# A change to a kernel

A Trainium2 kernel in raw Bass. Each change is traced through the code before it is run; then its result is given, and at the end why.

## The inputs

From the reference program:

~~~python
kernel_name = 'mk_adaln_ffn_d2_seqx_r8_81d26d'
~~~

The reference program's inputs, by name, type and shape:

~~~text
x: float32 [8, 128, 512]
itok_B_0_23: int32 [8]
itok_B_0_15: int32 [8]
L0_cond_W: float32 [512, 512]
L0_cond_b: float32 [512]
L0_cond_lora_As: float32 [32, 512, 16]
L0_cond_lora_Bs: float32 [32, 16, 512]
L0_ffn_A: float32 [4, 16, 512]
L0_ffn_B: float32 [4, 512, 16]
L0_ffn_Wr: float32 [4, 512]
L1_cond_weight: float32 [16, 512, 512]
L1_ffn_W_base: float32 [512, 512]
L1_ffn_b_base: float32 [512]
L1_ffn_W_gate: float32 [8, 512]
L1_ffn_A: float32 [8, 16, 512]
L1_ffn_B: float32 [8, 512, 16]
~~~

## The kernel

This version passes the check below. Parts that the changes do not touch are left out, as marked.

~~~python
import concourse.bass as bass
from concourse import mybir
from contextlib import ExitStack
def adaln_ffn_kernel(nc, xT_dram, xn_dram, head_dram, lora_dram, up0_dram, cond1_dram,
                     mix1_dram, up1_dram, bias1_dram, sidx_dram, slots_dram, out_dram):
    fp32 = mybir.dt.float32
    fp32r = mybir.dt.float32r
    i32 = mybir.dt.int32
    ALU = mybir.AluOpType
    ACT = mybir.ActivationFunctionType
    AX = mybir.AxisListType
    P = 128
    NB, T, D = out_dram.shape
    K = D // P
    E0 = 4
    E1 = 8
    R = 16
    U0 = E0 * R
    Q0 = E0 + U0
    Q1 = E1 + E1 * R
    M1 = Q1 + D
    OA = D // 2
    CA = Q1 + OA
    CB = D - OA
    NP = NB // 2
    NR = NB - 2
    WARM = 2
    LORA_SCALE = 2.0
    FFN0_SCALE = 4.0
    ctx = ExitStack()
    with ctx:
        def sb(name, shape, dt=fp32):
            return ctx.enter_context(nc.sbuf_tensor(name, shape, dt))
        def sem(name):
            return ctx.enter_context(nc.semaphore(name))
        xT = sb("xT", [P, NB, K, T])
        xn = sb("xn", [T, NB, D])
        C_BIAS = K * Q0
        C_ID = C_BIAS + K
        C_LOW0 = C_ID + P
        C_LOW1 = C_LOW0 + E0 * E0
        C_MINE = C_LOW1 + E1 * E1
        C_BASE = C_MINE + NB
# ... lines 44 to 46 left out
        ident = head[:, C_ID:C_LOW0]
# ... lines 48 to 51 left out
        sidx = sb("sidx", [P, 2], i32)
# ... lines 53 to 58 left out
        BROW = (2 * R, 0)
# ... lines 60 to 70 left out
        up0b = sb("up0b", [2 * U0, D], fp32r)
        biasf = sb("biasf", [2 * U0, D])
        mix1f = sb("mix1f", [P, K * M1])
        mix1h = sb("mix1h", [P, K * M1], fp32r)
        mix1l = sb("mix1l", [P, K * M1], fp32r)
        up1f = sb("up1f", [E1 * R, D])
        up1h = sb("up1h", [E1 * R, D], fp32r)
        up1l = sb("up1l", [E1 * R, D], fp32r)
        cond1f = [sb(f"cond1f{s}", [P, K, D]) for s in range(3)]
# ... lines 80 to 86 left out
        hw1 = [sb(f"hw1{s}", [T, E1 * R]) for s in range(2)]
        hw1Th = [sb(f"hw1Th{s}", [E1 * R, T], fp32r) for s in range(2)]
        hw1Tl = [sb(f"hw1Tl{s}", [E1 * R, T], fp32r) for s in range(2)]
        out_sb = [sb(f"out_sb{s}", [T, D]) for s in range(2)]
        def route_tiles(tag, nb, e):
            return {n: sb(f"{n}{tag}", [T, nb] + s) for n, s in dict(
                lg=[e], top=[1], low=[e], ex=[e], gt=[e, e], eq=[e, e], eqm=[e, e], ahead=[e, e],
                rank=[e], w=[e], total=[1], inv=[1], gate=[e]).items()}
        UNIT = [(0, 2), (2, NB)]
        r0 = [route_tiles(f"_0{u}", b1 - b0, E0) for u, (b0, b1) in enumerate(UNIT)]
        r1 = route_tiles("_1", 1, E1)
        def mix_part(t, part):
            at = t[:, 0:K * CA] if part == 0 else t[:, K * CA:K * M1]
            return at.rearrange("p (k n) -> p k n", k=K)
        bank = [ctx.enter_context(nc.psum_tensor(f"bank{i}", [P, 512], fp32)) for i in range(8)]
# ... lines 102 to 109 left out
        h0T_ps = bank[1][:, 0:T]
        hw0T_ps = [bank[3], bank[4], bank[7]]
        HWU = [(0, 2), (2, 6), (6, NB)]
        delta0_ps = [[bank[2], bank[3]], [bank[3], bank[7]], [bank[3], bank[7]], [bank[3], bank[3]]]
        y_ps = [bank[2] if b == 1 else bank[0] for b in range(NB)]
        yT_ps = bank[1]
        hw1T_ps = bank[2]
        outA_ps = [bank[5][:, 0:CA], bank[6][:, 0:CA]]
        outB_ps = [bank[4][:, 0:CB], bank[7][:, 0:CB]]
        sidx_in = sem("sidx_in")
        slots_in = sem("slots_in")
        idx_ready = sem("idx_ready")
        lora_in = sem("lora_in")
        HEAD = [(0, C_BASE + D), (C_BASE + D, C_BASE + 3 * D), (C_BASE + 3 * D, C_BASE + 4 * D)]
# ... lines 124 to 127 left out
        mix1_in = [sem(f"mix1_in{c}") for c in range(2)]
        up1_in = sem("up1_in")
        bias1_in = sem("bias1_in")
        cond1_in = [sem(f"cond1_in{s}") for s in range(3)]
        warm_zero = sem("warm_zero")
        pads_set = sem("pads_set")
# ... lines 134 to 157 left out
        hw0Tb_ready = sem("hw0Tb_ready")
# ... lines 159 to 161 left out
        bias1_hi = sem("bias1_hi")
        bias1_lo = sem("bias1_lo")
        delta0_done = sem("delta0_done")
        x1T_ready = sem("x1T_ready")
        mix1_hi = sem("mix1_hi")
        mix1_lo = [sem(f"mix1_lo{c}") for c in range(2)]
        up1_hi = sem("up1_hi")
        up1_lo = sem("up1_lo")
        cond1_hi = sem("cond1_hi")
        cond1_lo = sem("cond1_lo")
        x1_hi = sem("x1_hi")
        x1_lo = sem("x1_lo")
        yTf_ready = sem("yTf_ready")
        y_done = sem("y_done")
        y_ready = sem("y_ready")
# ... lines 177 to 184 left out
        hw1T_done = sem("hw1T_done")
        hw1T_hi = sem("hw1T_hi")
        hw1T_lo = sem("hw1T_lo")
        out_done = sem("out_done")
        out_ready = sem("out_ready")
        stored_last = [sem(f"stored_last{c}") for c in range(2)]
        stored = [sem(f"stored{s}") for s in range(2)]
        block = ctx.enter_context(nc.Block())
        @block.sync
        def _(sp):
            for c, (c0, c1) in enumerate(HEAD):
                sp.dma_start(head[:, c0:c1], head_dram[:, c0:c1]).then_inc(head_in[c], 16)
            def load_x(j):
                sp.dma_start(xT[:, 2 * j:2 * j + 2], xT_dram[:, 2 * j:2 * j + 2]).then_inc(x_in[j], 16)
            def load_xn(j):
                sp.dma_start(xn[:, 2 * j:2 * j + 2], xn_dram[:, 2 * j:2 * j + 2]).then_inc(xn_in[j], 16)
            def load_cond(b):
                s = sp.value_load(slots[0:1, b:b + 1], min_val=0, max_val=cond1_dram.shape[0] - 1)
                if b in (3, 4, 5):
                    sp.wait_ge(y_done, b - 2)
                elif b >= 6:
                    sp.wait_ge(cond1_lo, 2 * (b - 5))
                sp.dma_start(cond1f[b % 3][:], cond1_dram[bass.ds(s, 1)].rearrange("s p k n -> p (s k) n")
                             ).then_inc(cond1_in[b % 3], 16)
            def load_mix(c):
                cols = slice(0, K * CA) if c == 0 else slice(K * CA, K * M1)
                sp.dma_start(mix1f[:, cols], mix1_dram[:, cols]).then_inc(mix1_in[c], 16)
            load_x(0)
            sp.wait_ge(slots_in, 16)
            sp.wait_ge(idx_ready, 1)
            load_x(1)
            load_x(2)
            load_x(3)
            sp.dma_start(up0f[:], up0_dram).then_inc(up0_in, 16)
            load_cond(0)
            load_cond(1)
            load_mix(0)
            load_mix(1)
            load_cond(2)
            sp.dma_start(up1f[:], up1_dram).then_inc(up1_in, 16)
            sp.wait_ge(pads_set, 7)
            for row in (U0, U0 + 32):
                sp.dma_start(biasf[row:row + 1], bias1_dram).then_inc(bias1_in, 16)
            load_xn(0)
            load_cond(3)
            load_xn(1)
            load_cond(4)
            load_xn(2)
            load_cond(5)
            load_xn(3)
            load_cond(6)
            load_cond(7)
            sp.wait_ge(out_ready, 2 * NB - 1)
            sp.dma_start(out_dram[NB - 1, :, 0:OA], out_sb[1][:, 0:OA]).then_inc(stored_last[0], 16)
        @block.gpsimd
        def _(pool):
            TT = nc.gpsimd.tensor_tensor
            pool.wait_ge(idx_ready, 1)
            nc.gpsimd.indirect_dma_start(lora[:], None, lora_dram, bass.IndirectOffsetOnAxis(ap=idx[:, 0:1], axis=0)
                                         ).then_inc(lora_in, 16)
            for u in range(2):
                nc.gpsimd.memset(h0[u][:], 0.0).then_inc(pads_set, 1)
            pool.wait_ge(pads_set, 2)
            for u in range(2):
                nc.gpsimd.memset(h0[u][:, BROW[u] // R, 0:1], 1.0).then_inc(pads_set, 1)
            pool.wait_ge(pads_set, 4)
            nc.gpsimd.memset(biasf[U0:2 * U0], 0.0).then_inc(pads_set, 1)
            nc.gpsimd.memset(up0l[U0:2 * U0].bitcast(fp32), 0.0).then_inc(pads_set, 1)
            nc.gpsimd.memset(hw0Tb[U0:2 * U0].bitcast(fp32), 1.0).then_inc(pads_set, 1)
            pool.wait_ge(pads_set, 7)
            pool.wait_ge(up0_hi, 1)
            TT(up0l[0:U0], up0f[0:U0], up0h[0:U0].bitcast(fp32), ALU.subtract).then_inc(up0_lo, 1)
            TT(up0b[0:U0], up0f[0:U0], up0h[0:U0].bitcast(fp32), ALU.subtract).then_inc(up0b_lo, 1)
            pool.wait_ge(up0_lo, 1)
            pool.wait_ge(up0b_lo, 1)
            pool.wait_ge(hw0_ready, 6)
            for c in range(2):
                pool.wait_ge(mix1_hi, c + 1)
                half = slice(c * K // 2 * CA, (c + 1) * K // 2 * CA)
                TT(mix1l[:, half], mix1f[:, half], mix1h[:, half].bitcast(fp32), ALU.subtract).then_inc(mix1_lo[0], 1)
            pool.wait_ge(mix1_lo[0], 2)
            pool.wait_ge(hw0T_hi, 3)
            nc.gpsimd.tensor_copy(hw0Tb[0:U0], hw0T[0:U0]).then_inc(hw0Tb_ready, 1)
            pool.wait_ge(hw0Tb_ready, 1)
            pool.wait_ge(bias1_hi, 1)
            at = slice(U0 + 32, 2 * U0)
            TT(up0b[at], biasf[at], up0b[at].bitcast(fp32), ALU.subtract).then_inc(bias1_lo, 1)
            pool.wait_ge(bias1_lo, 1)
            pool.wait_ge(up1_hi, 1)
            TT(up1l[:], up1f[:], up1h[:].bitcast(fp32), ALU.subtract).then_inc(up1_lo, 1)
        @block.scalar
        def _(act):
            copy = nc.scalar.copy
            act.dma_start(sidx[:], sidx_dram).then_inc(sidx_in, 16)
            act.dma_start(slots[:], slots_dram).then_inc(slots_in, 16)
            def left_fold(c):
                src = fold_ps[c].rearrange("p k (a q) -> p k a q", a=1)
                ks = slice(2 * c, 2 * c + 2)
                act.wait_ge(fold_done, c + 1)
                copy(left[:, ks, 0:1, R:R + Q0], src).then_inc(left_first[c], 1)
                copy(left[:, ks, 1:NP, R:R + Q0], src.to_broadcast([P, 2, NP - 1, Q0])).then_inc(left_rest[c], 1)
            def h0_copy(u):
                b0, b1 = UNIT[u]
                act.wait_ge(x0_done, u + 1)
                act.wait_ge(pads_set, 4)
                for p in range(2):
                    copy(h0[u][:, b0 + p:b1:2], q0_ps[u][:, :, p * (R + 2 * Q0):p * (R + 2 * Q0) + R]
                         ).then_inc(h0_ready, 1)
            def h0T_copy(u):
                act.wait_ge(h0T_done, u + 1)
                copy(h0T[u][:], h0T_ps).then_inc(h0T_ready, 1)
            act.wait_ge(loraAT_done, 1)
            aT = loraAT_ps[:].rearrange("p (k j c r) -> p k j c r", k=K, j=NP, c=2)
            copy(left[:, :, :, 0:R], aT[:, :, :, 0]).then_inc(leftA_ready, 1)
            copy(left[:, :, :, R + Q0:], aT[:, :, :, 1]).then_inc(leftA_ready, 1)
            act.wait_ge(loraBT_done, 1)
            copy(loraBT[:], loraBT_ps[:].rearrange("p (k t) -> p k t", k=K)).then_inc(loraBT_ready, 1)
            left_fold(0)
            h0_copy(0)
            h0T_copy(0)
            act.wait_ge(up0_in, 16)
            copy(up0h[:], up0f[:]).then_inc(up0_hi, 1)
            def cond_hi(b, half):
                p = b % 2
                if half == 0:
                    act.wait_ge(cond1_in[b % 3], 16 * (b // 3 + 1))
                    if b >= 5:
                        act.wait_ge(y_done, b - 1)
                ks = slice(half * K // 2, (half + 1) * K // 2)
                copy(cond1h[p][:, ks], cond1f[b % 3][:, ks]).then_inc(cond1_hi, 1)
            def x_hi(b):
                p = b % 2
                act.wait_ge(x1T_ready, 4 + 2 * (b // 2))
                if b >= 5:
                    act.wait_ge(y_done, b - 1)
                copy(x1h[p][:], xT[:, b]).then_inc(x1_hi, 1)
            def exp0(u):
                act.wait_ge(low0_ready, u + 1)
                nc.scalar.activation(r0[u]["ex"][:], r0[u]["low"][:], ACT.Exp).then_inc(ex0_ready, 1)
            def hw0T_copy(c):
                b0, b1 = HWU[c]
                act.wait_ge(hw0T_done, c + 1)
                copy(hw0T[:, b0:b1], hw0T_ps[c][:, 0:(b1 - b0) * T].rearrange("p (b t) -> p b t", b=b1 - b0)
                     ).then_inc(hw0T_hi, 1)
            def mix_hi(cols):
                copy(mix1h[:, cols], mix1f[:, cols]).then_inc(mix1_hi, 1)
            def y_copy(b):
                act.wait_ge(y_done, b + 1)
                if b >= 2:
                    act.wait_ge(yT_done, b - 1)
                copy(y_sb[b % 2][:], y_ps[b][:]).then_inc(y_ready, 1)
            def yT_hi_copy(b):
                act.wait_ge(yT_done, b + 1)
                if b >= 3:
                    act.wait_ge(out_done, b - 1)
                copy(yTh[b % 2][:], yT_ps[:].rearrange("p (k t) -> p k t", k=K)).then_inc(yT_hi, 1)
            def yT_copy(b):
                act.wait_ge(yT_done, b + 1)
                copy(yTf, yT_ps[:].rearrange("p (k t) -> p k t", k=K)).then_inc(yTf_ready, 1)
            def exp1(b):
                act.wait_ge(low1_ready, b + 1)
                nc.scalar.activation(r1["ex"][:], r1["low"][:], ACT.Exp).then_inc(ex1_ready, 1)
            def hwT_hi(b):
                act.wait_ge(hw1T_done, b + 1)
                copy(hw1Th[b % 2][:], hw1T_ps[:, 0:T]).then_inc(hw1T_hi, 1)
            def store(b):
                act.wait_ge(out_ready, 2 * (b + 1))
                act.dma_start(out_dram[b], out_sb[b % 2][:]).then_inc(stored[b % 2], 16)
            exp0(0)
            hw0T_copy(0)
            h0_copy(1)
            h0T_copy(1)
            exp0(1)
            act.wait_ge(mix1_in[0], 16)
            mix_hi(slice(0, K // 2 * CA))
            y_copy(0)
            mix_hi(slice(K // 2 * CA, K * CA))
            yT_copy(0)
            hw0T_copy(1)
            hw0T_copy(2)
            act.wait_ge(mix1_in[1], 16)
            mix_hi(slice(K * CA, K * M1))
            y_copy(1)
            act.wait_ge(up1_in, 16)
            copy(up1h[:], up1f[:]).then_inc(up1_hi, 1)
            act.wait_ge(bias1_in, 32)
            copy(up0b[U0:2 * U0], biasf[U0:2 * U0]).then_inc(bias1_hi, 1)
            exp1(0)
            for b in range(1, NB - 2):
                x_hi(b + 2)
                cond_hi(b + 2, 0)
                hwT_hi(b - 1)
                yT_hi_copy(b)
                cond_hi(b + 2, 1)
                y_copy(b + 1)
                exp1(b)
                store(b - 1)
            hwT_hi(NB - 3)
            yT_hi_copy(NB - 2)
            y_copy(NB - 1)
# ... lines 385 to 398 left out
        def _(dve):
            TT = nc.vector.tensor_tensor
            nc.vector.memset(warm[:], 0.0).then_inc(warm_zero, 1)
            dve.wait_ge(sidx_in, 16)
            nc.vector.scalar_tensor_tensor(idx[:], sidx[:, 0:1], float(R), sidx[:, 1:2], ALU.mult, ALU.add
                                           ).then_inc(idx_ready, 1)
            dve.wait_ge(head_in[0], 16)
            nc.vector.tensor_copy(biasx[:], bias0.rearrange("p (k a) -> p k a", a=1)
                                  .to_broadcast([P, K, BROW[0] + 1])).then_inc(biasx_ready, 1)
            def left_fold(c):
                src = fold_ps[c].rearrange("p k (a q) -> p k a q", a=1)
                ks = slice(2 * c, 2 * c + 2)
                dve.wait_ge(fold_done, c + 1)
                nc.vector.tensor_copy(left[:, ks, 0:1, R:R + Q0], src).then_inc(left_first[c], 1)
                nc.vector.tensor_copy(left[:, ks, 1:NP, R:R + Q0], src.to_broadcast([P, 2, NP - 1, Q0])
                                      ).then_inc(left_rest[c], 1)
            left_fold(1)
            dve.wait_ge(loraq_done, 1)
            for b0, b1 in UNIT:
                nc.vector.scalar_tensor_tensor(
                    own_lora[:, b0:b1], loraq_ps.rearrange("p (a q) -> p a q", a=1).to_broadcast([P, b1 - b0, Q0]),
                    LORA_SCALE, mine[:, b0:b1].rearrange("p (b a) -> p b a", a=1).to_broadcast([P, b1 - b0, Q0]),
                    ALU.mult, ALU.mult).then_inc(own_ready, 1)
            dve.wait_ge(own_ready, 2)
            dve.wait_ge(biasq_done, 1)
            for row, (b0, b1) in zip(BROW, UNIT):
                nc.vector.tensor_copy(own_lora[row:row + 1, b0:b1], biasq_ps[row:row + 1]
                                      .rearrange("p (a q) -> p a q", a=1).to_broadcast([1, b1 - b0, Q0])
                                      ).then_inc(own_bias, 1)
            def route(r, logits, nb, e, low, chain, at, low_ready, ex_ready, b):
                def after(n):
                    dve.wait_ge(chain, at + n)
                lj = logits.rearrange("p b (a j) -> p b a j", a=1).to_broadcast([T, nb, e, e])
                le = logits.rearrange("p b (e a) -> p b e a", a=1).to_broadcast([T, nb, e, e])
# ... lines 433 to 440 left out
                nc.vector.reduce_max(r["top"][:].rearrange("p b a -> p (b a)"), logits, AX.X).then_inc(chain, 1)
                TT(r["gt"][:], lj, le, ALU.is_gt).then_inc(chain, 1)
                TT(r["eq"][:], lj, le, ALU.is_equal).then_inc(chain, 1)
                after(1)
                TT(r["low"][:], logits, r["top"][:].to_broadcast([T, nb, e]), ALU.subtract).then_inc(low_ready, 1)
                after(3)
                TT(nar(r["eqm"][:]), nar(r["eq"][:]), lowm, ALU.mult).then_inc(chain, 1)
                after(4)
                TT(r["ahead"][:], r["gt"][:], r["eqm"][:], ALU.add).then_inc(chain, 1)
                after(5)
                nc.vector.reduce_sum(r["rank"][:].rearrange("p b e -> p (b e)"),
                                     r["ahead"][:].rearrange("p b e j -> p (b e) j"), AX.X).then_inc(chain, 1)
                after(6)
                dve.wait_ge(ex_ready, b + 1)
                nc.vector.scalar_tensor_tensor(r["w"][:], r["rank"][:], 2.0, r["ex"][:], ALU.is_lt, ALU.mult
                                               ).then_inc(chain, 1)
# ... lines 457 to 461 left out
            def route0(u):
                chain = 11 * u
                b0, b1 = UNIT[u]
                nb = b1 - b0
                q = q0_ps[u][:, :, R:R + 2 * Q0].rearrange("p j (c q) -> p j c q", c=2)
                dve.wait_ge(q0_done, u + 1)
                nc.vector.tensor_copy(r0[u]["lg"][:].rearrange("p (j c) e -> p j c e", c=2), q[:, :, :, 0:E0]
                                      ).then_inc(route0_step, 1)
                route(r0[u], r0[u]["lg"][:], nb, E0, low0, route0_step, chain + 1, low0_ready, ex0_ready, u)
                nc.vector.scalar_tensor_tensor(r0[u]["gate"][:], r0[u]["w"][:], FFN0_SCALE,
                                               r0[u]["inv"][:].to_broadcast([T, nb, E0]),
                                               ALU.mult, ALU.mult).then_inc(route0_step, 1)
                dve.wait_ge(route0_step, chain + 11)
                for p in range(2):
                    if nb == 2:
                        TT(hw0[:, b0 + p].rearrange("p c (e r) -> p c e r", r=R),
                           q[:, 0, p, E0:Q0].rearrange("p (a e r) -> p a e r", a=1, r=R)
                           .to_broadcast([T, 2, E0, R]),
                           r0[u]["gate"][:, p].rearrange("p (a e d) -> p a e d", a=1, d=1)
                           .to_broadcast([T, 2, E0, R]), ALU.mult).then_inc(hw0_ready, 1)
                    else:
                        for c in range(2):
                            TT(hw0[:, b0 + p:b1:2, c].rearrange("p j (e r) -> p j e r", r=R),
                               q[:, :, p, E0:Q0].rearrange("p j (e r) -> p j e r", r=R),
                               r0[u]["gate"][:, p:nb:2].rearrange("p b (e a) -> p b e a", a=1)
                               .to_broadcast([T, nb // 2, E0, R]), ALU.mult).then_inc(hw0_ready, 1)
            def hw0T_low(c):
                b0, b1 = HWU[c]
                half = slice(U0, 2 * U0)
                dve.wait_ge(hw0T_hi, c + 1)
                TT(hw0T[half, b0:b1], hw0T_ps[c][half, 0:(b1 - b0) * T].rearrange("p (b t) -> p b t", b=b1 - b0),
                   hw0T[half, b0:b1].bitcast(fp32), ALU.subtract).then_inc(hw0T_lo, 1)
            def cond_lo(b, half):
                p = b % 2
                dve.wait_ge(cond1_hi, 2 * (b - 3) + half + 1)
                if half == 0 and b >= 5:
                    dve.wait_ge(y_done, b - 1)
                ks = slice(half * K // 2, (half + 1) * K // 2)
                TT(cond1l[p][:, ks], cond1f[b % 3][:, ks], cond1h[p][:, ks].bitcast(fp32), ALU.subtract
                   ).then_inc(cond1_lo, 1)
            def x_lo(b):
                p = b % 2
                dve.wait_ge(x1_hi, b - 2)
                if b >= 5:
                    dve.wait_ge(y_done, b - 1)
                TT(x1l[p][:], xT[:, b], x1h[p][:].bitcast(fp32), ALU.subtract).then_inc(x1_lo, 1)
            def delta_of(b, c):
                return delta0_ps[b // 2][c][:].rearrange("p (k b t) -> p k b t", k=2, b=2)
            def x1_early(b):
                for c in range(2):
                    dve.wait_ge(delta0_done, c + 1)
                    at = xT[:, b, 2 * c:2 * c + 2]
                    TT(at, delta_of(b, c)[:, :, b], at, ALU.add).then_inc(x1T_ready, 1)
            def x1_half(j, c):
                dve.wait_ge(delta0_done, 2 * j + c + 1)
                at = xT[:, 2 * j:2 * j + 2, 2 * c:2 * c + 2].rearrange("p b k t -> p k b t")
                TT(at, delta_of(2 * j, c), at, ALU.add).then_inc(x1T_ready, 1)
            def x1_pair(j):
                for c in range(2):
                    x1_half(j, c)
            def hwT_lo(b):
                dve.wait_ge(hw1T_hi, b + 1)
                TT(hw1Tl[b % 2][:], hw1T_ps[:, 0:T], hw1Th[b % 2][:].bitcast(fp32), ALU.subtract).then_inc(hw1T_lo, 1)
            def finish(b):
                p = b % 2
                dve.wait_ge(out_done, b + 1)
                if p == 0:
                    dve.wait_ge(xn_in[b // 2], 16)
                if b >= 2:
                    dve.wait_ge(stored[p], 16 * (b // 2))
                TT(out_sb[p][:, 0:OA], outA_ps[p][:, Q1:CA], xn[:, b, 0:OA], ALU.add).then_inc(out_ready, 1)
                if b == NB - 1:
                    dve.wait_ge(out_done, b + 2)
                TT(out_sb[p][:, OA:D], outB_ps[p], xn[:, b, OA:D], ALU.add).then_inc(out_ready, 1)
            ROUTE1 = 10
            def yT_low(b):
                dve.wait_ge(yT_hi, b)
                TT(yTl[b % 2][:], yT_ps[:].rearrange("p (k t) -> p k t", k=K), yTh[b % 2][:].bitcast(fp32),
                   ALU.subtract).then_inc(yT_lo, 1)
            def route1(b):
                p = b % 2
                dve.wait_ge(q1_done, b + 1)
                nc.vector.tensor_copy(r1["lg"][:, 0], outA_ps[p][:, 0:E1]).then_inc(route1_step, 1)
                route(r1, r1["lg"][:], 1, E1, low1, route1_step, ROUTE1 * b + 1, low1_ready, ex1_ready, b)
                if b >= 2:
                    dve.wait_ge(hw1T_done, b - 1)
                nc.vector.scalar_tensor_tensor(
                    hw1[p][:].rearrange("p (e r) -> p e r", r=R),
                    outA_ps[p][:, E1:Q1].rearrange("p (e r) -> p e r", r=R), r1["inv"][:, 0],
                    r1["w"][:].rearrange("p a e -> p e a").to_broadcast([T, E1, R]), ALU.mult, ALU.mult
                    ).then_inc(hw1_ready, 1)
            route0(0)
            hw0T_low(0)
            x1_early(0)
            x1_early(1)
            route0(1)
            hw0T_low(1)
            hw0T_low(2)
            x1_pair(1)
            route1(0)
            dve.wait_ge(mix1_hi, 3)
            tail = slice(K * CA, K * M1)
            TT(mix1l[:, tail], mix1f[:, tail], mix1h[:, tail].bitcast(fp32), ALU.subtract).then_inc(mix1_lo[1], 1)
            x1_pair(2)
            for b in range(1, NB - 2):
                cond_lo(b + 2, 0)
                hwT_lo(b - 1)
                yT_low(b)
                cond_lo(b + 2, 1)
                x_lo(b + 2)
                finish(b - 1)
                route1(b)
                if b < 3:
                    x1_half(3, b - 1)
            hwT_lo(NB - 3)
            yT_low(NB - 2)
            finish(NB - 3)
            yT_low(NB - 1)
            route1(NB - 2)
            hwT_lo(NB - 2)
            route1(NB - 1)
            hwT_lo(NB - 1)
            finish(NB - 2)
            finish(NB - 1)
        @block.tensor
        def _(pe):
            mm = nc.tensor.matmul
# ... lines 589 to 592 left out
            for k in range(K):
                last = mm(biasq_ps, biasx[:, k], probe0[:, k], start=k == 0, stop=k == K - 1)
            last.then_inc(biasq_done, 1)
            def fold_chunk(kf):
                pe.wait_ge(head_in[(0, 1, 1, 2)[kf]], 16)
                for kc in range(K):
                    last = mm(fold_ps[kc // 2][:, kc % 2], base0[:, kf, kc * P:(kc + 1) * P], probe0[:, kf],
                              start=kf == 0 and kc % 2 == 0, stop=kf == K - 1, skip_group_check=True)
                    if kf == K - 1 and kc % 2:
                        last.then_inc(fold_done, 1)
            def q0_batch(b, ks=range(K)):
                u = 0 if b < 2 else 1
                at = slice(0, R + Q0) if b % 2 == 0 else slice(R, R + Q0 + R)
                to = slice(0, R + Q0) if b % 2 == 0 else slice(R + Q0, W0)
                pe.wait_ge(x_in[b // 2], 16)
                for k in ks:
                    pe.wait_ge((left_rest if u else left_first)[k // 2], 1)
                    last = mm(q0_ps[u][:, (b - UNIT[u][0]) // 2, to], xT[:, b, k], left[:, k, b // 2, at],
                              start=k == 0 and b == UNIT[u][0], stop=False, skip_group_check=True)
                return last
            def h0_transpose(u):
                pe.wait_ge(h0_ready, 2 * (u + 1))
                nc.tensor.transpose(h0T_ps, h0[u][:].rearrange("p b r -> p (b r)"), ident).then_inc(h0T_done, 1)
            def q0_lora(u):
                b0, b1 = UNIT[u]
                pe.wait_ge(own_bias, 2)
                pe.wait_ge(h0T_ready, u + 1)
                mm(q0_ps[u][:, :, R:R + 2 * Q0], h0T[u][:], own_lora[:, b0:b1], start=False, stop=True,
                   skip_group_check=True).then_inc(q0_done, 1)
            def hw0_transpose(c):
                b0, b1 = HWU[c]
                pe.wait_ge(hw0_ready, 6 if c else 2)
                for b in range(b0, b1):
                    m = nc.tensor.transpose(hw0T_ps[c][:, (b - b0) * T:(b - b0 + 1) * T],
                                            hw0[:, b].rearrange("p c n -> p (c n)"), ident)
                m.then_inc(hw0T_done, 1)
            def delta0_half(j, c):
                pe.wait_ge(hw0T_lo, (1, 2, 2, 3)[j])
                pe.wait_ge(up0_lo, 1)
                pe.wait_ge(pads_set, 7)
                if j == 1:
                    if c == 0:
                        pe.wait_ge(x1T_ready, 4)
                    else:
                        pe.wait_ge(hw0T_lo, 3)
                elif j == 2:
                    pe.wait_ge(x1T_ready, 4 + c + 1)
                elif j == 3:
                    pe.wait_ge(x1T_ready, 4 + 2 + 1 + 2 * c)
                for k in (2 * c, 2 * c + 1):
                    ps = delta0_ps[j][c][:, k % 2 * 2 * T:(k % 2 + 1) * 2 * T]
                    cols = slice(k * P, (k + 1) * P)
                    mm(ps, up0h[:, cols], hw0T[:, 2 * j:2 * j + 2], start=True, stop=False)
                    last = mm(ps, up0l[:, cols], hw0T[:, 2 * j:2 * j + 2], start=False, stop=True)
                last.then_inc(delta0_done, 1)
            def y_plain(b, half):
                if half == 0:
                    pe.wait_ge(cond1_in[b], 16)
                    if b >= 2:
                        pe.wait_ge(y_ready, b)
                    if b == 1:
                        pe.wait_ge(x1T_ready, 4)
                pe.wait_ge(x1T_ready, 2 * b + half + 1 if b < 2 else 5 + half)
                for k in range(half * K // 2, (half + 1) * K // 2):
                    last = mm(y_ps[b][:], xT[:, b, k], cond1f[b][:, k], start=k == 0, stop=k == K - 1)
                if half:
                    last.then_inc(y_done, 1)
            def y_product(b, half):
                p = b % 2
                if half == 0:
                    pe.wait_ge(y_ready, b)
                    pe.wait_ge(x1_lo, b - 2)
                    pe.wait_ge(cond1_lo, 2 * (b - 2))
                    for k in range(K):
                        mm(y_ps[b][:], x1h[p][:, k], cond1h[p][:, k], start=k == 0, stop=False)
                    for k in range(K // 2):
                        mm(y_ps[b][:], x1h[p][:, k], cond1l[p][:, k], start=False, stop=False)
                else:
                    for k in range(K):
                        mm(y_ps[b][:], x1l[p][:, k], cond1h[p][:, k], start=False, stop=False)
                    for k in range(K // 2, K):
                        last = mm(y_ps[b][:], x1h[p][:, k], cond1l[p][:, k], start=False, stop=k == K - 1)
                    last.then_inc(y_done, 1)
            def hw_transpose(b):
                pe.wait_ge(hw1_ready, b + 1)
                if b == 0:
                    pe.wait_ge(y_ready, 2)
                if b >= 1:
                    pe.wait_ge(hw1T_lo, b)
                nc.tensor.transpose(hw1T_ps[:, 0:T], hw1[b % 2][:], ident).then_inc(hw1T_done, 1)
            def out_parts(b):
                return (outA_ps[b % 2][:, Q1:CA], slice(0, OA)), (outB_ps[b % 2], slice(OA, D))
            def add_delta0(b, parts=(0, 1)):
                if b == 0:
                    pe.wait_ge(hw0Tb_ready, 1)
                    pe.wait_ge(up0b_lo, 1)
                    pe.wait_ge(bias1_lo, 1)
                    pe.wait_ge(pads_set, 7)
                for ps, cols in [out_parts(b)[i] for i in parts]:
                    mm(ps, hw0T[:, b], up0h[:, cols], start=False, stop=False, skip_group_check=True)
                    mm(ps, hw0Tb[:, b], up0b[:, cols], start=False, stop=False, skip_group_check=True)
            def low_rank(b, each=False):
                p = b % 2
                if b == 0:
                    pe.wait_ge(up1_lo, 1)
                pe.wait_ge(hw1T_lo, b + 1)
                for ps, cols in out_parts(b):
                    mm(ps, hw1Th[p][:], up1h[:, cols], start=False, stop=False, skip_group_check=True)
                    mm(ps, hw1Th[p][:], up1l[:, cols], start=False, stop=False, skip_group_check=True)
                    m = mm(ps, hw1Tl[p][:], up1h[:, cols], start=False, stop=True, skip_group_check=True)
                    if each:
                        m.then_inc(out_done, 1)
                if not each:
                    m.then_inc(out_done, 1)
            def y_transpose(b):
                pe.wait_ge(y_ready, b + 1)
                if b == 1:
                    pe.wait_ge(yTf_ready, 1)
                if b >= 2:
                    pe.wait_ge(yT_lo, b - 1)
                for k in range(K):
                    m = nc.tensor.transpose(yT_ps[:, k * T:(k + 1) * T], y_sb[b % 2][:, k * P:(k + 1) * P], ident)
                m.then_inc(yT_done, 1)
            def mix_chunk(b, part, k):
                ps = (outA_ps, outB_ps)[part][b % 2]
                h, l = mix_part(mix1h, part), mix_part(mix1l, part)
                mm(ps, yTh[b % 2][:, k], h[:, k], start=k == 0, stop=False, skip_group_check=True)
                mm(ps, yTh[b % 2][:, k], l[:, k], start=False, stop=False, skip_group_check=True)
                return mm(ps, yTl[b % 2][:, k], h[:, k], start=False, stop=k == K - 1, skip_group_check=True)
            def mix_plain(b, part):
                ps = (outA_ps, outB_ps)[part][b % 2]
                for k in range(K):
                    m = mm(ps, yTf[:, k], mix_part(mix1f, part)[:, k], start=k == 0, stop=k == K - 1,
                           skip_group_check=True)
                return m
            def banks_free(b):
                if b >= 2:
                    pe.wait_ge(out_ready, 2 * (b - 1))
            def mix_first(b, amid=None):
                pe.wait_ge(yT_lo, b)
                banks_free(b)
                for k in range(K):
                    if k == K // 2 and amid:
                        amid()
                    m = mix_chunk(b, 0, k)
                m.then_inc(q1_done, 1)
            def mix_second(b):
                for k in range(K):
                    mix_chunk(b, 1, k)
# ... lines 742 to 745 left out
            for k in range(K):
                last = nc.tensor.transpose(loraAT_ps[:, k * P:(k + 1) * P], lora[:, k * P:(k + 1) * P], ident)
            last.then_inc(loraAT_done, 1)
            for k in range(K):
                last = nc.tensor.transpose(loraBT_ps[:, k * P:(k + 1) * P], lora[:, D + k * P:D + (k + 1) * P], ident)
            last.then_inc(loraBT_done, 1)
            fold_chunk(3)
            pe.wait_ge(loraBT_ready, 1)
            for k in range(K):
                last = mm(loraq_ps, loraBT[:, k], probe0[:, k], start=k == 0, stop=k == K - 1)
            last.then_inc(loraq_done, 1)
            pe.wait_ge(leftA_ready, 2)
            for half in (range(0, 2), range(2, 4)):
                for b in range(2):
                    last = q0_batch(b, half)
            last.then_inc(x0_done, 1)
            q0_batch(2, range(0, 2))
            h0_transpose(0)
# ... lines 764 to 782 left out
            pe.wait_ge(yTf_ready, 1)
            pe.wait_ge(mix1_in[0], 16)
            mix_plain(0, 0).then_inc(q1_done, 1)
            for c in range(2):
                delta0_half(1, c)
            pe.wait_ge(hw0T_lo, 3)
            pe.wait_ge(mix1_in[1], 16)
            mix_plain(0, 1)
            for c in range(2):
                delta0_half(2, c)
            for b in range(1, NB - 2):
                if b == 1:
                    y_plain(2, 0)
                else:
                    y_product(b + 1, 0)
                hw_transpose(b - 1)
                y_transpose(b)
                if b == 1:
                    y_plain(2, 1)
                else:
                    y_product(b + 1, 1)
                add_delta0(b - 1)
                low_rank(b - 1)
                if b == 1:
                    delta0_half(3, 0)
                    pe.wait_ge(mix1_lo[0], 2)
                    pe.wait_ge(mix1_lo[1], 1)
                if b == 2:
                    delta0_half(3, 1)
                mix_first(b)
                mix_second(b)
            y_product(NB - 1, 0)
            hw_transpose(NB - 3)
            y_transpose(NB - 2)
            y_product(NB - 1, 1)
            add_delta0(NB - 3)
            low_rank(NB - 3)
# ... lines 820 to 829 left out
            m.then_inc(q1_done, 1)
            mix_second(NB - 2)
            hw_transpose(NB - 2)
            mix_second(NB - 1)
            add_delta0(NB - 2)
            low_rank(NB - 2)
            add_delta0(NB - 1, (1,))
            hw_transpose(NB - 1)
            add_delta0(NB - 1, (0,))
            low_rank(NB - 1, each=True)
def kernel(x, itok_B_0_23, itok_B_0_15, L0_cond_W, L0_cond_b, L0_cond_lora_As, L0_cond_lora_Bs, L0_ffn_A, L0_ffn_B,
           L0_ffn_Wr, L1_cond_weight, L1_ffn_W_base, L1_ffn_b_base, L1_ffn_W_gate, L1_ffn_A, L1_ffn_B):
    import numpy as np
    import concourse.bacc as bacc
    from concourse import mybir
    from concourse.bass_utils import run_bass_kernel_spmd
    P = 128
    def rows(a):
        a = np.asarray(a)
        n, d = a.shape
        return np.ascontiguousarray(a.T.reshape(d // P, P, n).transpose(1, 0, 2))
    x = np.asarray(x)
    NB, T, D = x.shape
    K = D // P
    W = np.asarray(L0_cond_W)
    As, Bs = np.asarray(L0_cond_lora_As), np.asarray(L0_cond_lora_Bs)
    S, _, R = As.shape
    A0, B0, Wr = np.asarray(L0_ffn_A), np.asarray(L0_ffn_B), np.asarray(L0_ffn_Wr)
    A1, B1, Wg = np.asarray(L1_ffn_A), np.asarray(L1_ffn_B), np.asarray(L1_ffn_W_gate)
    V = np.asarray(L1_cond_weight)
    E0, E1 = Wr.shape[0], Wg.shape[0]
    CA = E1 + E1 * R + D // 2
    def lower(e):
        return np.tile(np.tril(np.ones((e, e), np.float32), -1).reshape(1, e * e), (P, 1))
    mix = rows(np.concatenate([Wg, A1.reshape(E1 * R, D), np.asarray(L1_ffn_W_base)]))
    arrays = {
        "xT": x.reshape(NB, T, K, P).transpose(3, 0, 2, 1),
        "xn": x.transpose(1, 0, 2),
        "head": np.concatenate([rows(np.concatenate([Wr, A0.reshape(E0 * R, D)])).reshape(P, -1),
                                np.asarray(L0_cond_b).reshape(K, P).T, np.eye(P, dtype=np.float32),
                                lower(E0), lower(E1), np.repeat(np.eye(NB, dtype=np.float32), R, 0),
                                W.reshape(K, P, D).transpose(1, 0, 2).reshape(P, K * D)], 1),
        "lora": np.concatenate([As.transpose(0, 2, 1), Bs], 2).reshape(S * R, 2 * D),
        "up0": np.tile(B0.transpose(0, 2, 1).reshape(E0 * R, D), (2, 1)),
        "cond1": V.transpose(0, 2, 1).reshape(V.shape[0], K, P, D).transpose(0, 2, 1, 3),
        "mix1": np.concatenate([mix[:, :, :CA].reshape(P, -1), mix[:, :, CA:].reshape(P, -1)], 1),
        "up1": B1.transpose(0, 2, 1).reshape(E1 * R, D),
        "bias1": np.asarray(L1_ffn_b_base).reshape(1, D),
        "sidx": np.stack([np.repeat(np.asarray(itok_B_0_23), R), np.tile(np.arange(R), NB)], 1).astype(np.int32),
        "slots": np.asarray(itok_B_0_15).reshape(1, NB).astype(np.int32),
    }
    nc = bacc.Bacc("TRN2", target_bir_lowering=False, num_devices=1)
    ins, args = {}, []
    for name, a in arrays.items():
        a = np.ascontiguousarray(a)
        ins[f"{name}_dram"] = a
        args.append(nc.dram_tensor(f"{name}_dram", a.shape, mybir.dt.from_np(a.dtype), kind="ExternalInput").ap())
    args.append(nc.dram_tensor("out_dram", (NB, T, D), mybir.dt.float32, kind="ExternalOutput").ap())
    adaln_ffn_kernel(nc, *args)
    r = run_bass_kernel_spmd(nc, [ins], core_ids=[0])
    return r.results[0]["out_dram"]
~~~

## The check

Each version is built for the chip and then run in the instruction-level simulator with its race detector on. The run must end, and the outputs must be finite and agree with the reference within bounds. A version can fail by a data race, a semaphore race, a deadlock, NaN or inf, wrong values, a read of memory that it has not written, or a refusal by the build. The simulator fills memory that was never written with NaN and refuses most reads of bytes that still belong to an earlier tile. The race detector takes semaphore waits and drains, with what follows from them, as order. Queue order serves between TensorE's matmuls and transposes, except in the row-tile case below; on another engine it does not order a compute instruction's write after an earlier compute instruction's read, whatever the distance. It also counts as data races, when nothing orders them, two engines on one PSUM bank and 32-partition quadrant, reads included; two matmuls from different row tiles of one tiling mode into one bank and quadrant; and two Pool instructions in which different Q7 cores both read or both write the same 16 partitions, the cores being counted from each operand's start partition. A wait on an engine's compute instruction covers its earlier compute instructions. Most reads of SBUF or PSUM bytes last written under another tensor's name are refused, padding included.

## Change 1, to the kernel above

~~~diff
--- before.py
+++ after.py
@@ -25,6 +25,7 @@
     NP = NB // 2
     NR = NB - 2
     WARM = 2
+    FIRST = 3
     LORA_SCALE = 2.0
     FFN0_SCALE = 4.0
     ctx = ExitStack()
@@ -113,7 +114,7 @@
         delta0_ps = [[bank[2], bank[3]], [bank[3], bank[7]], [bank[3], bank[7]], [bank[3], bank[3]]]
         y_ps = [bank[2] if b == 1 else bank[0] for b in range(NB)]
         yT_ps = bank[1]
-        hw1T_ps = bank[2]
+        hw1T_ps = [bank[2][:, 0:T] if b < NB - 1 else bank[0][:, 0:T] for b in range(NB)]
         outA_ps = [bank[5][:, 0:CA], bank[6][:, 0:CA]]
         outB_ps = [bank[4][:, 0:CB], bank[7][:, 0:CB]]
         sidx_in = sem("sidx_in")
@@ -192,6 +193,7 @@
         block = ctx.enter_context(nc.Block())
         @block.sync
         def _(sp):
+            sp.dma_start(sidx[:], sidx_dram).then_inc(sidx_in, 16)
             for c, (c0, c1) in enumerate(HEAD):
                 sp.dma_start(head[:, c0:c1], head_dram[:, c0:c1]).then_inc(head_in[c], 16)
             def load_x(j):
@@ -200,31 +202,31 @@
                 sp.dma_start(xn[:, 2 * j:2 * j + 2], xn_dram[:, 2 * j:2 * j + 2]).then_inc(xn_in[j], 16)
             def load_cond(b):
                 s = sp.value_load(slots[0:1, b:b + 1], min_val=0, max_val=cond1_dram.shape[0] - 1)
-                if b in (3, 4, 5):
+                if 3 <= b < FIRST + 3:
                     sp.wait_ge(y_done, b - 2)
-                elif b >= 6:
-                    sp.wait_ge(cond1_lo, 2 * (b - 5))
+                elif b >= FIRST + 3:
+                    sp.wait_ge(cond1_lo, 2 * (b - 2 - FIRST))
                 sp.dma_start(cond1f[b % 3][:], cond1_dram[bass.ds(s, 1)].rearrange("s p k n -> p (s k) n")
                              ).then_inc(cond1_in[b % 3], 16)
             def load_mix(c):
                 cols = slice(0, K * CA) if c == 0 else slice(K * CA, K * M1)
                 sp.dma_start(mix1f[:, cols], mix1_dram[:, cols]).then_inc(mix1_in[c], 16)
+            sp.wait_ge(pads_set, 1)
             load_x(0)
-            sp.wait_ge(slots_in, 16)
-            sp.wait_ge(idx_ready, 1)
             load_x(1)
             load_x(2)
             load_x(3)
             sp.dma_start(up0f[:], up0_dram).then_inc(up0_in, 16)
+            sp.wait_ge(slots_in, 16)
             load_cond(0)
+            sp.dma_start(up1f[:], up1_dram).then_inc(up1_in, 16)
+            sp.wait_ge(pads_set, 7)
+            for row in (U0, U0 + 32):
+                sp.dma_start(biasf[row:row + 1], bias1_dram).then_inc(bias1_in, 16)
             load_cond(1)
             load_mix(0)
             load_mix(1)
             load_cond(2)
-            sp.dma_start(up1f[:], up1_dram).then_inc(up1_in, 16)
-            sp.wait_ge(pads_set, 7)
-            for row in (U0, U0 + 32):
-                sp.dma_start(biasf[row:row + 1], bias1_dram).then_inc(bias1_in, 16)
             load_xn(0)
             load_cond(3)
             load_xn(1)
@@ -257,6 +259,13 @@
             TT(up0b[0:U0], up0f[0:U0], up0h[0:U0].bitcast(fp32), ALU.subtract).then_inc(up0b_lo, 1)
             pool.wait_ge(up0_lo, 1)
             pool.wait_ge(up0b_lo, 1)
+            pool.wait_ge(up1_hi, 1)
+            TT(up1l[:], up1f[:], up1h[:].bitcast(fp32), ALU.subtract).then_inc(up1_lo, 1)
+            pool.wait_ge(up1_lo, 1)
+            pool.wait_ge(bias1_hi, 1)
+            at = slice(U0 + 32, 2 * U0)
+            TT(up0b[at], biasf[at], up0b[at].bitcast(fp32), ALU.subtract).then_inc(bias1_lo, 1)
+            pool.wait_ge(bias1_lo, 1)
             pool.wait_ge(hw0_ready, 6)
             for c in range(2):
                 pool.wait_ge(mix1_hi, c + 1)
@@ -265,17 +274,9 @@
             pool.wait_ge(mix1_lo[0], 2)
             pool.wait_ge(hw0T_hi, 3)
             nc.gpsimd.tensor_copy(hw0Tb[0:U0], hw0T[0:U0]).then_inc(hw0Tb_ready, 1)
-            pool.wait_ge(hw0Tb_ready, 1)
-            pool.wait_ge(bias1_hi, 1)
-            at = slice(U0 + 32, 2 * U0)
-            TT(up0b[at], biasf[at], up0b[at].bitcast(fp32), ALU.subtract).then_inc(bias1_lo, 1)
-            pool.wait_ge(bias1_lo, 1)
-            pool.wait_ge(up1_hi, 1)
-            TT(up1l[:], up1f[:], up1h[:].bitcast(fp32), ALU.subtract).then_inc(up1_lo, 1)
         @block.scalar
         def _(act):
             copy = nc.scalar.copy
-            act.dma_start(sidx[:], sidx_dram).then_inc(sidx_in, 16)
             act.dma_start(slots[:], slots_dram).then_inc(slots_in, 16)
             def left_fold(c):
                 src = fold_ps[c].rearrange("p k (a q) -> p k a q", a=1)
@@ -308,14 +309,14 @@
                 p = b % 2
                 if half == 0:
                     act.wait_ge(cond1_in[b % 3], 16 * (b // 3 + 1))
-                    if b >= 5:
+                    if b >= FIRST + 2:
                         act.wait_ge(y_done, b - 1)
                 ks = slice(half * K // 2, (half + 1) * K // 2)
                 copy(cond1h[p][:, ks], cond1f[b % 3][:, ks]).then_inc(cond1_hi, 1)
             def x_hi(b):
                 p = b % 2
                 act.wait_ge(x1T_ready, 4 + 2 * (b // 2))
-                if b >= 5:
+                if b >= FIRST + 2:
                     act.wait_ge(y_done, b - 1)
                 copy(x1h[p][:], xT[:, b]).then_inc(x1_hi, 1)
             def exp0(u):
@@ -346,36 +347,38 @@
                 nc.scalar.activation(r1["ex"][:], r1["low"][:], ACT.Exp).then_inc(ex1_ready, 1)
             def hwT_hi(b):
                 act.wait_ge(hw1T_done, b + 1)
-                copy(hw1Th[b % 2][:], hw1T_ps[:, 0:T]).then_inc(hw1T_hi, 1)
+                copy(hw1Th[b % 2][:], hw1T_ps[b]).then_inc(hw1T_hi, 1)
             def store(b):
                 act.wait_ge(out_ready, 2 * (b + 1))
                 act.dma_start(out_dram[b], out_sb[b % 2][:]).then_inc(stored[b % 2], 16)
             exp0(0)
             hw0T_copy(0)
-            h0_copy(1)
-            h0T_copy(1)
-            exp0(1)
-            act.wait_ge(mix1_in[0], 16)
-            mix_hi(slice(0, K // 2 * CA))
-            y_copy(0)
-            mix_hi(slice(K // 2 * CA, K * CA))
-            yT_copy(0)
-            hw0T_copy(1)
-            hw0T_copy(2)
-            act.wait_ge(mix1_in[1], 16)
-            mix_hi(slice(K * CA, K * M1))
-            y_copy(1)
             act.wait_ge(up1_in, 16)
             copy(up1h[:], up1f[:]).then_inc(up1_hi, 1)
             act.wait_ge(bias1_in, 32)
             copy(up0b[U0:2 * U0], biasf[U0:2 * U0]).then_inc(bias1_hi, 1)
+            h0_copy(1)
+            h0T_copy(1)
+            exp0(1)
+            y_copy(0)
+            act.wait_ge(mix1_in[0], 16)
+            mix_hi(slice(0, K // 2 * CA))
+            mix_hi(slice(K // 2 * CA, K * CA))
+            yT_copy(0)
+            act.wait_ge(mix1_in[1], 16)
+            mix_hi(slice(K * CA, K * M1))
+            hw0T_copy(1)
+            hw0T_copy(2)
+            y_copy(1)
             exp1(0)
             for b in range(1, NB - 2):
-                x_hi(b + 2)
-                cond_hi(b + 2, 0)
+                if b + 2 >= FIRST:
+                    x_hi(b + 2)
+                    cond_hi(b + 2, 0)
                 hwT_hi(b - 1)
                 yT_hi_copy(b)
-                cond_hi(b + 2, 1)
+                if b + 2 >= FIRST:
+                    cond_hi(b + 2, 1)
                 y_copy(b + 1)
                 exp1(b)
                 store(b - 1)
@@ -493,16 +496,16 @@
                    hw0T[half, b0:b1].bitcast(fp32), ALU.subtract).then_inc(hw0T_lo, 1)
             def cond_lo(b, half):
                 p = b % 2
-                dve.wait_ge(cond1_hi, 2 * (b - 3) + half + 1)
-                if half == 0 and b >= 5:
+                dve.wait_ge(cond1_hi, 2 * (b - FIRST) + half + 1)
+                if half == 0 and b >= FIRST + 2:
                     dve.wait_ge(y_done, b - 1)
                 ks = slice(half * K // 2, (half + 1) * K // 2)
                 TT(cond1l[p][:, ks], cond1f[b % 3][:, ks], cond1h[p][:, ks].bitcast(fp32), ALU.subtract
                    ).then_inc(cond1_lo, 1)
             def x_lo(b):
                 p = b % 2
-                dve.wait_ge(x1_hi, b - 2)
-                if b >= 5:
+                dve.wait_ge(x1_hi, b - FIRST + 1)
+                if b >= FIRST + 2:
                     dve.wait_ge(y_done, b - 1)
                 TT(x1l[p][:], xT[:, b], x1h[p][:].bitcast(fp32), ALU.subtract).then_inc(x1_lo, 1)
             def delta_of(b, c):
@@ -521,7 +524,7 @@
                     x1_half(j, c)
             def hwT_lo(b):
                 dve.wait_ge(hw1T_hi, b + 1)
-                TT(hw1Tl[b % 2][:], hw1T_ps[:, 0:T], hw1Th[b % 2][:].bitcast(fp32), ALU.subtract).then_inc(hw1T_lo, 1)
+                TT(hw1Tl[b % 2][:], hw1T_ps[b], hw1Th[b % 2][:].bitcast(fp32), ALU.subtract).then_inc(hw1T_lo, 1)
             def finish(b):
                 p = b % 2
                 dve.wait_ge(out_done, b + 1)
@@ -555,20 +558,25 @@
             x1_early(0)
             x1_early(1)
             route0(1)
+            dve.wait_ge(mix1_hi, 3)
+            tail = slice(K * CA, K * M1)
+            TT(mix1l[:, tail], mix1f[:, tail], mix1h[:, tail].bitcast(fp32), ALU.subtract).then_inc(mix1_lo[1], 1)
             hw0T_low(1)
             hw0T_low(2)
             x1_pair(1)
             route1(0)
-            dve.wait_ge(mix1_hi, 3)
-            tail = slice(K * CA, K * M1)
-            TT(mix1l[:, tail], mix1f[:, tail], mix1h[:, tail].bitcast(fp32), ALU.subtract).then_inc(mix1_lo[1], 1)
-            x1_pair(2)
             for b in range(1, NB - 2):
-                cond_lo(b + 2, 0)
+                if b > 1 and b + 2 >= FIRST:
+                    cond_lo(b + 2, 0)
                 hwT_lo(b - 1)
                 yT_low(b)
-                cond_lo(b + 2, 1)
-                x_lo(b + 2)
+                if b == 1:
+                    x1_pair(2)
+                    if b + 2 >= FIRST:
+                        cond_lo(b + 2, 0)
+                if b + 2 >= FIRST:
+                    cond_lo(b + 2, 1)
+                    x_lo(b + 2)
                 finish(b - 1)
                 route1(b)
                 if b < 3:
@@ -578,8 +586,8 @@
             finish(NB - 3)
             yT_low(NB - 1)
             route1(NB - 2)
+            route1(NB - 1)
             hwT_lo(NB - 2)
-            route1(NB - 1)
             hwT_lo(NB - 1)
             finish(NB - 2)
             finish(NB - 1)
@@ -647,22 +655,22 @@
                 last.then_inc(delta0_done, 1)
             def y_plain(b, half):
                 if half == 0:
-                    pe.wait_ge(cond1_in[b], 16)
+                    pe.wait_ge(cond1_in[b % 3], 16 * (b // 3 + 1))
                     if b >= 2:
                         pe.wait_ge(y_ready, b)
                     if b == 1:
                         pe.wait_ge(x1T_ready, 4)
-                pe.wait_ge(x1T_ready, 2 * b + half + 1 if b < 2 else 5 + half)
+                pe.wait_ge(x1T_ready, 2 * b + half + 1 if b < 2 else 2 * (b // 2) + 3 + half)
                 for k in range(half * K // 2, (half + 1) * K // 2):
-                    last = mm(y_ps[b][:], xT[:, b, k], cond1f[b][:, k], start=k == 0, stop=k == K - 1)
+                    last = mm(y_ps[b][:], xT[:, b, k], cond1f[b % 3][:, k], start=k == 0, stop=k == K - 1)
                 if half:
                     last.then_inc(y_done, 1)
             def y_product(b, half):
                 p = b % 2
                 if half == 0:
                     pe.wait_ge(y_ready, b)
-                    pe.wait_ge(x1_lo, b - 2)
-                    pe.wait_ge(cond1_lo, 2 * (b - 2))
+                    pe.wait_ge(x1_lo, b - FIRST + 1)
+                    pe.wait_ge(cond1_lo, 2 * (b - FIRST + 1))
                     for k in range(K):
                         mm(y_ps[b][:], x1h[p][:, k], cond1h[p][:, k], start=k == 0, stop=False)
                     for k in range(K // 2):
@@ -677,9 +685,11 @@
                 pe.wait_ge(hw1_ready, b + 1)
                 if b == 0:
                     pe.wait_ge(y_ready, 2)
-                if b >= 1:
+                if 1 <= b < NB - 1:
                     pe.wait_ge(hw1T_lo, b)
-                nc.tensor.transpose(hw1T_ps[:, 0:T], hw1[b % 2][:], ident).then_inc(hw1T_done, 1)
+                if b == NB - 1:
+                    pe.wait_ge(y_ready, NB)
+                nc.tensor.transpose(hw1T_ps[b], hw1[b % 2][:], ident).then_inc(hw1T_done, 1)
             def out_parts(b):
                 return (outA_ps[b % 2][:, Q1:CA], slice(0, OA)), (outB_ps[b % 2], slice(OA, D))
             def add_delta0(b, parts=(0, 1)):
@@ -791,14 +801,14 @@
             for c in range(2):
                 delta0_half(2, c)
             for b in range(1, NB - 2):
-                if b == 1:
-                    y_plain(2, 0)
+                if b + 1 < FIRST:
+                    y_plain(b + 1, 0)
                 else:
                     y_product(b + 1, 0)
                 hw_transpose(b - 1)
                 y_transpose(b)
-                if b == 1:
-                    y_plain(2, 1)
+                if b + 1 < FIRST:
+                    y_plain(b + 1, 1)
                 else:
                     y_product(b + 1, 1)
                 add_delta0(b - 1)
@@ -810,6 +820,8 @@
                 if b == 2:
                     delta0_half(3, 1)
                 mix_first(b)
+                if b == 1:
+                    pe.wait_ge(x1T_ready, 8)
                 mix_second(b)
             y_product(NB - 1, 0)
             hw_transpose(NB - 3)
@@ -833,9 +845,8 @@
             mix_second(NB - 1)
             add_delta0(NB - 2)
             low_rank(NB - 2)
-            add_delta0(NB - 1, (1,))
             hw_transpose(NB - 1)
-            add_delta0(NB - 1, (0,))
+            add_delta0(NB - 1)
             low_rank(NB - 1, each=True)
 def kernel(x, itok_B_0_23, itok_B_0_15, L0_cond_W, L0_cond_b, L0_cond_lora_As, L0_cond_lora_Bs, L0_ffn_A, L0_ffn_B,
            L0_ffn_Wr, L1_cond_weight, L1_ffn_W_base, L1_ffn_b_base, L1_ffn_W_gate, L1_ffn_A, L1_ffn_B):
~~~

### Trace

Step 1. The hunks, in order.
- `FIRST = 3`, a constant.
- `hw1T_ps` becomes a list: bank 2 for b = 0..6, bank 0 for b = 7.
- SP: the sidx DMA is first; `pads_set >= 1` replaces the `slots_in` and `idx_ready` waits before `load_x`; `slots_in` precedes `load_cond(0)`; up1 and bias1 loads precede `load_cond(1)`.
- Pool: the up1l and up0b[96:128] subtractions move before `hw0_ready`.
- ACT: up1h and up0b copies, `y_copy(0)`, the tail `mix_hi` and `hw0T_copy(1),(2)` change places; guards use `FIRST`.
- DVE: mix1l tail moves before `hw0T_low(1)`; `x1_pair(2)` and `cond_lo(3,0)` move after `yT_low(1)`; `route1(7)` precedes `hwT_lo(6)`.
- PE: `FIRST` in counts; `hw_transpose(7)` waits on `y_ready` 8; new `x1T_ready` 8 before `mix_second(1)`; `add_delta0(7)` is whole again.

Step 2. `FIRST` arithmetic. `load_cond`: 3..5 wait y_done 1..3; b = 6, 7 wait cond1_lo 2*(b-5) = 2, 4. `x_lo(3)` waits x1_hi 1; `y_product(3)` waits x1_lo 1, cond1_lo 2; `y_product(7)` waits 5 and 10. `y_plain(2)`: cond1_in[2] at 16, x1T_ready 2*1+3+half = 5, 6. All equal the old numbers. `b + 2 >= FIRST` is always true in 1..5.

Step 3. SP start. Can the gate `pads_set >= 1` hang? Pool's first memset needs `idx_ready`, made by DVE after `sidx_in`, whose DMA SP issues first. No cycle. Two h0 memsets increment pads_set in a row, but value 1 comes from the first, in one in-order instruction stream, and load_x does not depend on which. `value_load` of slots still follows `slots_in` 16; ACT issues that DMA first. The bias rows wait for pads_set 7, so the biasf memset has finished; Pool reaches 7 needing nothing from SP beyond sidx.

Step 4. Pool. `up1_hi` comes from ACT after `hw0T_copy(0)`, which needs `hw0T_done` 1, from hw0_ready 2, from `route0(0)`. Pool has already given up0_lo, up0b_lo and the pads, so PE's delta0_half(0) is not held. `bias1_hi` follows `bias1_in` 32. Between the Pool subtractions stand `up1_lo` and `bias1_lo` waits, which matters because the Trainium skill's GPSIMD page says consecutive Pool instructions are not a barrier between Q7 cores. ACT's up0b[64:128] and Pool's earlier up0b[0:64] are disjoint. hw0Tb_ready is incremented last; no later Pool wait needed it.

Step 5. Can DVE's earlier `dve.wait_ge(mix1_hi, 3)` deadlock? ACT now passes y_copy(0), two mix_hi, yT_copy(0), then the tail. y_copy(0) needs x1T_ready 1, 2, and x1_early(0),(1) precede the wait on DVE. exp0(1) precedes it too, so route0(1) completes. yT_copy(0) needs y_transpose(0), in left-out PE lines. If a line there waited for hw0T_lo 2 before that transpose, the old code would have stuck too, since `yT_copy(0)` already stood before `hw0T_copy(1)`. The same argument covers hw0T_hi 2. mix1_in[1] depends only on SP, whose `load_mix(1)` has no unmet wait. After that, hw0T_copy(1),(2) proceed and hw0T_low follows. The tail columns of mix1l are disjoint from Pool's.

Step 6. Bank 1: is `y_transpose(0)` after h0T_copy(1)? y_copy(0) follows h0T_copy(1) on ACT, and y_ready 1 is waited on. Ordered.

Step 7. `x1_pair(2)`, trip b = 1. x1T_ready is 6 after x1_pair(1). ACT's x_hi(3) waits 4+2*1 = 6. PE runs delta0_half(2,0) and (2,1) before the loop, so delta0_done reaches 6. DVE: hwT_lo(0), yT_low(1), then x1_pair(2) raises 7 and 8. PE's delta0_half(3,0), into bank 3, waits 7, covering the read of delta0(2,0). Bank 7 holds delta0(2,1), and `mix_second(1)` writes outB_ps[1] = bank 7. Formerly yT_lo 1 covered that read; now it precedes it. `pe.wait_ge(x1T_ready, 8)` sits exactly before the first matmul into bank 7. mix_first(1) writes bank 6 only.

Can that wait hang? DVE gets to x1_pair(2) in this trip needing hw1T_hi 1, yT_hi 1 and delta0_done 6. PE's y_plain(2) and low_rank(0) need y_ready 2 and hw1T_lo 1, both earlier. x1_half(3,0) then gives 9, which delta0_half(3,1) awaits at b = 2. x_hi(4) waits 8, x_hi(6) waits 10: reached by b = 2's second half.

Step 8. cond_lo(3,0) later at b = 1: cond1_lo still counts 1, 2 in order; finish(0) and route1(1) follow. ACT's cond_hi does not await it. No cycle.

Step 9. `route1(7)` before `hwT_lo(6)`. The old hwT_lo(6) wait implied hw1_ready 7, so that route1(6)'s last read of `r1["w"]` and `r1["inv"]` was finished. Is the rewrite now a race? In route1(7), `after(1)` waits on the reduce_max of that call, and a wait on an engine's instruction covers earlier ones; `w` is written after `after(6)` and `ex1_ready`. lg and top of route1(6) had readers covered by that call's own later chain waits. hw1[1] waits hw1T_done 6, the transpose b = 5. q1_done 8 is issued on PE before hw_transpose(6), so no cycle arises; exp1(7) in the left-out ACT lines may stand on either side of hwT_hi(6), since hw_transpose(6) needs only hw1_ready 7 and hw1T_lo 6.

Step 10. Bank 5: add_delta0(6) after hw_transpose(6), which awaited route1(6)'s reads. low_rank(6) awaits hw1T_lo 7, now after route1(7); nothing route1(7) needs comes after it.

Step 11. Bank 0 at b = 7. The last user is y_ps[7], read by y_copy(7); `pe.wait_ge(y_ready, NB)` is 8. hw1Th[1] and hw1Tl[1] are overwritten after hw1T_done 8, past low_rank(5) on PE and past hwT_lo(5), because low_rank(6) awaited hw1T_lo 7. hwT_hi(7) then hwT_lo(7) on bank 0 are chained by hw1T_hi 8. add_delta0(7) writes bank 6 after hw1_ready 8, covering route1(7)'s reads. The transpose output is [128, T] as before.

Step 12. No fault found. The riskiest new access is mix_second(1) into bank 7 against x1_half(2,1); it is closed by `pe.wait_ge(x1T_ready, 8)`. Left-out tail lines on ACT and PE carry the remaining doubt. The forecast is a pass.

Verdict before the run: it passes the check (chance of passing: 86 in 100).

### Result

The version passed the check. It also gave the right result on a Trainium2 chip.

## Why change 1 passed

A near version failed with a data race:

~~~text
PsumBankConflict: PSUM bank conflict (core 0): PE WRITE(bank7) and the earlier DVE READ(bank7) both use PSUM bank 7, partitions 0-31, and nothing orders them: the earlier instruction is DVE instruction #65 and engine PE is only synchronized with DVE instructions through #64.
Prior Instruction I-518 : DVE TensorTensor wait:S[delta0_done]>=6 out=[dt.float32@xT_set+2304:[[4096, 128], [128, 2], [512, 2], [1, 128]]] in=[dt.float32@bank7_set:[[512, 128], [1, 512]], dt.float32@xT_set+2304:[[4096, 128], [128, 2], [512, 2], [1, 128]]] op=AluOpType.add  update:S[x1T_ready]++1
[cut]
~~~

From that version to this one:

~~~diff
--- before.py
+++ after.py
@@ -821,4 +821,6 @@
                     delta0_half(3, 1)
                 mix_first(b)
+                if b == 1:
+                    pe.wait_ge(x1T_ready, 8)
                 mix_second(b)
             y_product(NB - 1, 0)
~~~

The change moves `x1_pair(2)` on VectorE from before the loop to after `yT_low(1)`. Its `x1_half(2, 1)` reads `delta0_ps[2][1]`, which is bank 7. `mix_second(1)` then starts `outB_ps[1]`, also bank 7.

In the kernel before, the reads came earlier in VectorE's stream than `yT_low(1)`, so `pe.wait_ge(yT_lo, b)` in `mix_first(1)` covered them. After the move `yT_lo` 1 is raised before those reads. The other earlier wait, the one for 7 in `delta0_half(3, 0)`, covers only `x1_half(2, 0)`. The new `pe.wait_ge(x1T_ready, 8)` stands directly before `mix_second(1)`, and 8 is the increment of `x1_half(2, 1)`.

The near version lacks only those two lines. Its message names a VectorE add waiting on `S[delta0_done]>=6`, reading bank 7 and writing xT at +2304 = 4*512 + 2*128, which is batches 4 and 5, c = 1: exactly `x1_half(2, 1)`. TensorE was synchronized through #64 but not #65. The write is likely the first matmul of `mix_second(1)`, as the printed message does not name it further.

The deciding rule is in the message and in the Trainium skill's page on PSUM: two engines on one bank and quadrant must be ordered.

The trace in hindsight. Step 7 decided it: it found that `yT_lo` 1 no longer covers the bank 7 read and that `x1T_ready` 8 does, and the near version's message confirms this pair of places. Steps 5 and 9 rested partly on left-out TensorE and ScalarE lines: the wait before `y_transpose(0)`, the place of `exp1(7)`, and the tail in which `q1_done` reaches 8. The pass settles that these cause no hang or reported race in the simulator, and the chip run gave the right result.

To carry over. When PSUM reads are moved later on one engine, check whether the semaphore that used to cover them is now raised before them, and whether what the bank's next writer waits on covers the last moved read, as a wait on the count that this read itself raises, or on a later compute instruction of its engine, does.
